# A change to a kernel

A Trainium2 kernel in raw Bass. Each change is traced through the code before it is run; then its result is given, and at the end why.

## The inputs

The reference program's inputs, by name, type and shape:

~~~text
x: float32 [32, 128, 128]
ctx_1024: float32 [32, 77, 128]
L0_xattn_Wq: float32 [128, 128]
L0_xattn_bq: float32 [128]
L0_xattn_Wk: float32 [128, 128]
L0_xattn_bk: float32 [128]
L0_xattn_Wv: float32 [128, 128]
L0_xattn_bv: float32 [128]
L0_xattn_Wo: float32 [128, 128]
L0_xattn_bo: float32 [128]
L0_ffn_Wg: float32 [8, 128]
L0_ffn_W1: float32 [8, 256, 128]
L0_ffn_b1: float32 [8, 256]
L0_ffn_W2: float32 [8, 256, 128]
L0_ffn_b2: float32 [8, 256]
L0_ffn_W3: float32 [8, 128, 256]
L0_ffn_b3: float32 [8, 128]
L1_xattn_Wq: float32 [128, 128]
L1_xattn_bq: float32 [128]
L1_xattn_Wk: float32 [128, 128]
L1_xattn_bk: float32 [128]
L1_xattn_Wv: float32 [128, 128]
L1_xattn_bv: float32 [128]
L1_xattn_Wp: float32 [128, 128]
L1_xattn_bp: float32 [128]
L1_ffn_rW: float32 [128, 8]
L1_ffn_rb: float32 [8]
L1_ffn_W1: float32 [8, 128, 512]
L1_ffn_b1: float32 [8, 512]
L1_ffn_W2: float32 [8, 512, 128]
L1_ffn_b2: float32 [8, 128]
L1_ffn_sW1: float32 [2, 128, 512]
L1_ffn_sb1: float32 [2, 512]
L1_ffn_sW2: float32 [2, 512, 128]
L1_ffn_sb2: float32 [2, 128]
~~~

## The kernel

This version passes the check below. Parts that the changes do not touch are left out, as marked.

~~~python
import numpy as np
import concourse.bass as bass
from concourse import mybir
from contextlib import ExitStack
F32 = mybir.dt.float32
F32R = mybir.dt.float32r
BF16 = mybir.dt.bfloat16
F16 = mybir.dt.float16
I32 = mybir.dt.int32
ALU = mybir.AluOpType
ACT = mybir.ActivationFunctionType
AX = mybir.AxisListType
P = 128
NT = 32
NK = 77
H = 16
DH = P // H
HG = 4
NG = H // HG
E = 8
TOPK = 2
NSH = 2
NPAIR = NT * TOPK
BLK = 256
NB = (NPAIR * P + E * (BLK - 1)) // BLK
# ... lines 26 to 34 left out
NWB = 5
NXR = 8
AHEAD = NXR - 2
NYB = 4
NQ = -(-2 * NB // NYB)
ROW = P + 2
NTOK = NT * P
PITCH = NTOK + BLK
ND = NB - TOPK * NTOK // BLK
NPAD = E + ND
GT = 4
NGRP = NT // GT
CT = GT
NCH = NT // CT
NPS = CT * TOPK
HALF = H // 2
SPAN = HALF * NK
NCK = -(-SPAN // P)
VB = 2 * 6 * 32
V_STAGE = 2 * GT * VB
KVC = P + 2 * H
NC1S = NSH * (F1 // P)
SCALE = float(1.0 / np.sqrt(np.float32(DH)))
EPS = 1e-5
BIG = 3.0e38
K_ID = 0
K_TRI = K_ID + P
K_PAIR = K_TRI + P
K_SAME = K_PAIR + P
K_BD = K_SAME + P
K_H16 = K_BD + P
K_H4 = K_H16 + H
K_REV = K_H4 + HG
K_LT = K_REV + E
K_LE = K_LT + E * E
K_TILE = K_LE + E * E
K_BASE = K_TILE + NB
K_N = K_BASE + E
D_X = GT * 6 * 32
D_N = D_X + GT * P
def constants():
    c = np.zeros((P, K_N), np.float32)
    i = np.arange(P)
    c[:, K_ID:K_TRI] = np.eye(P)
    c[:, K_TRI:K_PAIR] = i[:, None] < i[None, :]
    same = i[:, None] % E == i[None, :] % E
    c[:, K_PAIR:K_SAME] = same & (i[:, None] // E < i[None, :] // E)
    c[:, K_SAME:K_BD] = same
    c[:, K_BD:K_H16] = i[:, None] // DH == i[None, :] // DH
    c[:, K_H16:K_H4] = i[:, None] // DH == np.arange(H)
    c[:, K_H4:K_REV] = i[:, None] // DH % HG == np.arange(HG)
    e = np.arange(E)
# ... lines 87 to 93 stand in the diff
    return b % 3 + 2 * (b // 3)
def value_pieces():
    out = []
    for h in range(HALF):
        for c in range(NCK):
            f0, f1 = max(h * NK, c * P), min((h + 1) * NK, (c + 1) * P)
            if f0 < f1:
                b = 3 * (h // HG) + c - 2 * (h // HG)
                out.append((h, f0 - h * NK, f1 - h * NK, f0 - c * P, b * 32 + h % HG * DH))
    return out
NVP = len(value_pieces())
CX_FIRST, CX_MID, CX_LAST = range(2), range(2, 4), range(4, NGRP)
def spread_constants():
    c = np.zeros((P, D_N), np.float32)
    k, f = np.arange(P), np.arange(P)
    for t in range(GT):
        for b in range(6):
            for r in range(P):
                h = (P * chunk_of(b) + r) // NK
                if h // HG == b // 3:
                    at = (t * 6 + b) * 32 + t * HG + h % HG
                    c[r, [at, at + 16]] = 1.0
        src = 32 * (f // 32) + HG * t + f % 32 // DH
        c[:, D_X + t * P:D_X + (t + 1) * P] = k[:, None] == src[None, :]
    return c
def after(eng, sem, count):
    if isinstance(count, int) and count <= 0:
        return
    eng.wait_ge(sem, count)
def live(n):
    return 0 <= n < NGRP
W_K0 = 4
W_Q0 = W_K0 + P
W_HEAD = W_Q0 + P
W_V0 = W_HEAD
W_O0 = W_V0 + P
W_R0 = W_O0 + P
W_Q1 = W_R0 + E
# ... lines 132 to 136 left out
def build(nc, a, out):
    ctx = ExitStack()
    with ctx:
        sems = {}
        def S(name):
            if name not in sems:
                sems[name] = ctx.enter_context(nc.semaphore(name))
            return sems[name]
        def sb(name, shape, dt=F32):
            return ctx.enter_context(nc.sbuf_tensor(name, shape, dt))
        x_sb = sb("x_sb", [P, NT, P])
        xa = sb("xa", [P, NT, TOPK, ROW])
        ids = sb("ids", [P, NPAIR], I32)
        w_all = sb("w_all", [P, NWB * WMAX])
        w_blk = [w_all[:, i * WMAX:(i + 1) * WMAX] for i in range(NWB)]
        w_sh = sb("w_sh", [P, WSC])
        sb2 = sb("sb2", [P, 1])
        cst = sb("cst", [P, K_N])
# ... lines 155 to 161 left out
        tri = sb("tri", [P, P], BF16)
        pairm = sb("pairm", [P, P], BF16)
        same = sb("same", [P, P], BF16)
        ones_b = sb("ones_b", [P, 1], BF16)
        ones_row = sb("ones_row", [1, P])
        ident = cst[:, K_ID:K_TRI]
        kvm_all = sb("kvm_all", [P, NT * KVC])
        wide = [sb(f"wide{g}", [P, 512]) for g in range(NG)]
        smax = [sb(f"smax{i}", [P, 2 * HG]) for i in range(2)]
        sm = [sb(f"sm{i}", [P, NCK * P]) for i in range(2)]
        kf4 = sb("kf4", [P, GT * NK])
        rden = sb("rden", [P, P])
        rdx = sb("rdx", [P, GT * P])
        cxm = sb("cxm", [P, 3, GT * H])
        lent = [sb(f"lent{i}", [P, 1024])[:] for i in range(2)]
        lg = sb("lg", [P, NT, E])
        lg2 = sb("lg2", [P, CT, E])
        eqs = sb("eqs", [P, CT, E])
        top = sb("top", [P, TOPK, CT])
        first = sb("first", [P, TOPK, CT])
        high_ = [sb(f"high{i}", [P, CT], I32) for i in range(2)]
        oh = sb("oh", [P, NT, TOPK, E], BF16)
        delta = [sb(f"delta{i}", [P, CT]) for i in range(2)]
        exd = [sb(f"exd{i}", [P, CT]) for i in range(2)]
        wsum = sb("wsum", [P, CT])
        gate = [xa[:, :, c, P + 1:P + 2].rearrange("p t o -> p (t o)") for c in range(TOPK)]
        csum = sb("csum", [P, NCH, P], BF16)
        cnt = sb("cnt", [P, E])
        cnt_i = sb("cnt_i", [P, E], I32)
        til_i = sb("til_i", [P, E], I32)
        til = sb("til", [P, E])
        tmp64 = sb("tmp64", [P, 2, E, E])
        t_end = sb("t_end", [P, E])
        tail_i = sb("tail_i", [1, E], I32)
        tail = sb("tail", [1, E])
        eblk = sb("eblk", [1, NB])
        posn = sb("posn", [P, TOPK * CT, E])
        slot = sb("slot", [P, TOPK * CT])
# ... lines 200 to 207 stand in the diff
        hg = [sb(f"hg{i}", [P, NC0, BLK]) for i in range(2)]
        hT = [sb(f"hT{i}", [P, NC1, BLK]) for i in range(2)]
        ysb = [sb(f"ysb{i}", [P, 2, P]) for i in range(NYB)]
        xeT_all = sb("xeT_all", [P, NT * P])
        hS = [sb(f"hS{i}", [P, GT * P]) for i in range(4)]
        cxk = wide + hS
        yS = [sb(f"yS{i}", [P, GT * P]) for i in range(2)]
        ctx_all = xeT_all[:, 0:NT * NK]
        dcst = xeT_all[:, NT * NK:NT * NK + D_N]
        pT = [[w[:] for w in ws] for ws in (wide, hS)]
        kblk = [[b[i][:].rearrange("p c n -> p (c n)")[:, k * HG * NK:(k + 1) * HG * NK]
                 for b, k in ((hT, 0), (hT, 1), (hT, 2), (hg, 0))] for i in range(2)]
        qT4 = yS
        xn0, xnT0, oT0, xeT0 = lent[0][:, 0:512], lent[0][:, 512:1024], lent[1][:, 0:512], lent[1][:, 512:1024]
        xn4, xnT4 = (hT[0][:, 2 * i:2 * i + 2, :].rearrange("p c n -> p (c n)") for i in range(2))
        oT4 = hT[1][:, 0:2, :].rearrange("p c n -> p (c n)")
        qb4, e4, eT4, o4 = (w[:] for w in wide)
        fmax4 = sb("fmax4", [P, GT * H])
        frec4 = sb("frec4", [P, GT, 2 * H])
        bns = [sb(f"bns{w}", [P, GT, 6]) for w in range(2)]
        mv4 = [sb(f"mv4{w}", [P, GT, 2]) for w in range(2)]
        ve4 = [sb(f"ve4{w}", [P, GT]) for w in range(2)]
        rstd4 = [sb(f"rstd4{w}", [P, GT]) for w in range(2)]
        nmr4 = [sb(f"nmr4{w}", [P, GT]) for w in range(2)]
        ebase = sb("ebase", [P, GT])
        half4 = sb("half4", [P, GT])
        pairs = [ctx.enter_context(nc.psum_tensor(f"pair{i}", [P, 1024], F32)) for i in range(2)]
        high = [ctx.enter_context(nc.psum_tensor(f"bank{i}", [P, 512], F32)) for i in range(4, 8)]
        bank = [p[:, i * 512:(i + 1) * 512] for p in pairs for i in range(2)] + high
        nums = pairs[1][:].rearrange("p (t c) -> p t c", t=GT)
        xs_dram = [nc.dram_tensor(f"xs_sorted{l}", (E * PITCH + ND * BLK, ROW), F32).ap() for l in range(2)]
        y_dram = [nc.dram_tensor(f"y_tok{l}", (TOPK * NTOK + NPAD * BLK, P), F32).ap() for l in range(2)]
        block = ctx.enter_context(nc.Block())
        def vm(u, t):
            at = (GT * (u % 2) + t) * VB
            return w_all[:, at:at + VB]
        def value_stage(u):
            at = V_STAGE + u % 2 * GT * P
            return w_all[0:NK, at:at + GT * P]
# ... lines 247 to 251 left out
            return bank[6 + l]
        def chunk(w, c, n):
            return w[:, c * n:(c + 1) * n]
        @block.sync
        def _(sp):
            def inputs(t0, t1, name):
                sp.dma_start(x_sb[:, t0:t1, :], a["x"][t0:t1].rearrange("b s d -> s b d")).then_inc(S(name), 16)
            def row(i, n, name):
                sp.dma_start(bias[:, i, :], a[n].partition_broadcast(P)).then_inc(S(name), 16)
            def contexts(t0, t1, name):
                sp.dma_start(ctx_all[:, t0 * NK:t1 * NK].rearrange("d (t k) -> d t k", k=NK),
                             a["ctxT"][t0:t1].rearrange("t d k -> d t k")).then_inc(S(name), 16)
            inputs(0, GT, "x_in0")
            contexts(0, GT, "ctx_in0")
            sp.dma_start(wa[:, 0:W_HEAD], a["wa"][:, 0:W_HEAD]).then_inc(S("head_in"), 16)
            sp.dma_start(cst[:], a["cst"]).then_inc(S("cst_in"), 16)
            sp.dma_start(wa[:, W_HEAD:W_N], a["wa"][:, W_HEAD:W_N]).then_inc(S("wa_in"), 16)
            row(1, "bo0", "bias_in0")
            row(3, "bk1", "bias_in0")
            inputs(GT, 2 * GT, "x_in1")
            sp.dma_start(dcst, a["dcst"]).then_inc(S("dcst_in"), 16)
            contexts(GT, NT, "ctx_in")
            inputs(2 * GT, NT, "x_in")
            row(2, "bq1", "bias_in1")
            row(5, "bp1", "bias_in1")
            sp.dma_start(rb[:], a["rb"].partition_broadcast(P)).then_inc(S("bias_in1"), 16)
            def values(u):
                sp.wait_ge(S("v_kept"), u + 1)
                after(sp, S("pvn_done"), GT * (u - 1))
                at = GT * (u % 2) * VB
                blocks = w_all[:, at:at + GT * VB].rearrange("p (x c) -> p x c", c=VB // 2)
                stage = value_stage(u).rearrange("k (x c) -> k x c", c=P // 2)
                for h, k0, k1, r0, col in value_pieces():
                    sp.dma_start(blocks[r0:r0 + k1 - k0, :, col:col + DH], stage[k0:k1, :, h * DH:(h + 1) * DH])\
                        .then_inc(S("vm_ready"), 16)
            values(0)
            sp.dma_start(ids[:], a["ids"]).then_inc(S("ids_in"), 16)
            sp.dma_start(w_sh[:], a["ws"]).then_inc(S("ws_in"), 16)
# ... lines 290 to 296 stand in the diff
                wsrc = a[f"w{l}"]
                wc = (W0C, W1C)[l]
                def block_weights(u):
                    after(sp, S("y_sum"), u - NWB + 1)
                    b = u - l * NB
                    e = sp.value_load(e_i[0:1, 0, b:b + 1], min_val=0, max_val=E - 1)
                    sp.dma_start(w_blk[u % NWB][:, 0:wc], wsrc[bass.ds(e, 1)].rearrange("o p c -> p (o c)"))\
                        .then_inc(S(f"w_in{u % NWB}"), 16)
                def block_rows(u):
# ... lines 306 to 311 stand in the diff
                    r = sp.value_load(tail_i[0:1, k:k + 1], min_val=0, max_val=(E - 1) * PITCH + NTOK)
                    sp.dma_start(xs_dram[l][bass.ds(r, BLK), :], a["pads"][k]).then_inc(S("xs_padded"), 16)
                u0, u1 = l * NB, (l + 1) * NB
                sp.wait_ge(S("tails"), l + 1)
# ... lines 316 to 329 stand in the diff
                    if u + AHEAD < u1:
                        block_rows(u + AHEAD)
                sp.wait_ge(S("low_set"), l + 1)
                landed = [sp.value_load(low_i[0:1, k:k + 1], min_val=2 * 16, max_val=2 * 16 * NQ) for k in range(NYB)]
                for k in range(NYB):
                    sp.wait_ge(S(f"y_out{k}"), landed[k])
                results(l, 0, "low_in")
                for k in range(NYB):
                    sp.wait_ge(S(f"y_out{k}"), 2 * 16 * len(range(k, u1, NYB)))
                results(l, 1, "high_in")
            def results(l, c, name):
                for g in range(NGRP):
                    r = c * NTOK + g * GT * P
                    sp.dma_start(xa[:, GT * g:GT * (g + 1), c, 0:P],
                                 y_dram[l][r:r + GT * P, :].rearrange("(t p) d -> p t d", p=P))\
                        .then_inc(S(f"{name}{g}"), 16)
            routed(0)
            routed(1)
            for g in range(NGRP):
                sp.wait_ge(S("x_final"), g + 1)
                sp.dma_start(out[g * GT:(g + 1) * GT].rearrange("b s d -> s b d"),
                             x_sb[:, g * GT:(g + 1) * GT, :]).then_inc(S("stored"), 16)
            sp.wait_ge(S("stored"), 16 * NGRP)
        @block.gpsimd
        def _(pool):
            g = nc.gpsimd
            g.memset(half4[:], -0.5).then_inc(S("pool_const"), 1)
            g.memset(ebase[:], float(np.exp(1.0))).then_inc(S("pool_const"), 1)
            g.memset(ones_row[:], 1.0).then_inc(S("pool_const"), 1)
            g.memset(w_all[:, 0:2 * GT * VB], 0.0).then_inc(S("pool_const"), 1)
            for i in range(2):
                g.memset(sm[i][:, SPAN:NCK * P], 0.0).then_inc(S("pool_const"), 1)
            for i in range(2):
                g.memset(kvm_all[:].rearrange("p (t c) -> p t c", t=NT)[:, i::2, P:P + 1], 1.0).then_inc(S("pool_const"), 1)
            pool.wait_ge(S("pool_const"), 8)
            links = [0]
            def link(ins):
                links[0] += 1
                ins.then_inc(S("pool_link"), 1)
                pool.wait_ge(S("pool_link"), links[0])
            def inverse_std(l, w, name, u):
                pool.wait_ge(S(f"{name}_var"), NGRP * l + u + 1)
                if name == "ln" and l == 0:
                    after(pool, S("xn_ready0"), u)
                link(g.tensor_scalar(ve4[w][:], mv4[w][:, :, 1], EPS, None, ALU.add))
                link(g.tensor_tensor(rstd4[w][:], ve4[w][:], half4[:], ALU.pow))
                link(g.tensor_tensor(nmr4[w][:], mv4[w][:, :, 0], rstd4[w][:], ALU.mult))
                g.tensor_scalar(nmr4[w][:], nmr4[w][:], -1.0, None, ALU.mult).then_inc(S(f"{name}_norm"), 1)
            def gate_exp(l, c):
                k = NCH * l + c
                pool.wait_ge(S("delta"), k + 1)
                if k == 0:
                    pool.wait_ge(S("ids_in"), 16)
                hi, ts = high_[c % 2], slice(c * CT, (c + 1) * CT)
                to = ids[:].rearrange("p (t c) -> p t c", c=TOPK)
                for i, op in ((0, ALU.add), (1, ALU.subtract)):
                    g.tensor_tensor(xa[:, ts, i, P].bitcast(I32), to[:, ts, i], hi[:], op).then_inc(S("ids_set"), 1)
                g.tensor_tensor(exd[c % 2][:], ebase[:], delta[c % 2][:], ALU.pow).then_inc(S("gexp"), 1)
            def scatter(l, c, a_, b):
                pool.wait_ge(S("slots"), NCH * l + c + 1)
                pool.wait_ge(S("ids_set"), TOPK * (NCH * l + c + 1))
                for j in range(a_, b):
                    i = NPS * c + j
                    g.indirect_dma_start(xs_dram[l], bass.IndirectOffsetOnAxis(ap=slot_i[:, i:i + 1], axis=0),
                                         xa[:, GT * c + j // TOPK, j % TOPK, :], None).then_inc(S(f"rows{l}"), 16)
            def attention0():
                def residual_bias(u):
                    pool.wait_ge(S("xn_ready0"), u + 1)
                    pool.wait_ge(S("bias0_ready"), 1)
                    xg = x_sb[:, GT * u:GT * (u + 1), :]
                    g.tensor_tensor(xg, xg, bias[:, 0, :].unsqueeze(1).to_broadcast([P, GT, P]), ALU.add)\
                        .then_inc(S("x_bias0"), 1)
                def keys(u):
                    pool.wait_ge(S("kf_ready"), u + 1)
                    after(pool, S("s_done"), 2 * GT * (u - 1))
                    for t in range(GT):
                        last = g.tensor_tensor(kblk[u % 2][t].rearrange("p (h k) -> p h k", h=HG),
                                               kf4[:, t * NK:(t + 1) * NK].unsqueeze(1).to_broadcast([P, HG, NK]),
                                               cst[:, K_H4:K_REV].unsqueeze(2).to_broadcast([P, HG, NK]), ALU.mult)
                    last.then_inc(S("kblk_ready"), 1)
                for v in range(-1, NGRP + 3):
                    if live(v - 3):
                        scatter(0, v - 3, 0, 2)
                    if live(v + 1):
                        inverse_std(0, 0, "ln", v + 1)
                    if live(v - 3):
                        scatter(0, v - 3, 2, 4)
                    if live(v - 1):
                        residual_bias(v - 1)
                    if v == -1:
                        pool.wait_ge(S("cst_in"), 16)
                    if live(v + 1):
                        keys(v + 1)
                    if v == -1:
                        g.tensor_copy(kvm_all[:].rearrange("p (t c) -> p t c", t=NT)[:, :, P + H:KVC],
                                      cst[:, K_H16:K_H4].unsqueeze(1).to_broadcast([P, NT, H])).then_inc(S("kvm_const"), 1)
                    if live(v - 3):
                        scatter(0, v - 3, 4, 6)
                        if v == NGRP:
                            scatter(0, v - 3, 6, NPS)
                    if live(v - 2):
                        gate_exp(0, v - 2)
                    if live(v - 3) and v != NGRP:
                        scatter(0, v - 3, 6, NPS)
                    if live(v - 1):
                        inverse_std(0, 1, "lne", v - 1)
            def attention1():
                for u in range(-2, NGRP + 2):
                    if live(u + 1):
                        inverse_std(1, 0, "ln", u + 1)
                    if live(u - 2):
                        scatter(1, u - 2, 3, NPS)
                    if live(u - 1):
                        gate_exp(1, u - 1)
                        scatter(1, u - 1, 0, 3)
                    if live(u):
                        inverse_std(1, 1, "lne", u)
            def results(l):
                for u in range(l * NB, (l + 1) * NB):
                    pool.wait_ge(S("y_ready"), u + 1)
                    for t in range(2):
                        g.indirect_dma_start(y_dram[l], bass.IndirectOffsetOnAxis(
                            ap=xr[u % NXR][:, t, P:P + 1].bitcast(I32), axis=0), ysb[u % NYB][:, t, :], None)\
                            .then_inc(S(f"y_out{u % NYB}"), 16)
            attention0()
            results(0)
            attention1()
            results(1)
        @block.scalar
        def _(act):
            s_ = nc.scalar
            act.wait_ge(S("pool_const"), 8)
            act.wait_ge(S("head_in"), 16)
            def copy_out(dst, src):
                return s_.activation(dst, src, ACT.Copy)
            def normed(w, t, dst, src):
                return s_.activation(dst, src, ACT.Identity, bias=nmr4[w][:, t:t + 1], scale=rstd4[w][:, t:t + 1])
            def keep_input(l, u):
                act.wait_ge(S("lne_norm"), NGRP * l + u + 1)
                for t in range(GT):
                    last = normed(1, t, xa[:, GT * u + t, :, 0:P],
                                  x_sb[:, GT * u + t, :].unsqueeze(1).to_broadcast([P, TOPK, P]))
                last.then_inc(S(f"xe_ready{l}"), 1)
            def norm_input(l, u, dst):
                act.wait_ge(S("ln_norm"), NGRP * l + u + 1)
                for t in range(GT):
                    last = normed(0, t, dst[:, t * P:(t + 1) * P], x_sb[:, GT * u + t, :])
                last.then_inc(S(f"xn_ready{l}"), 1)
            def context_values(g):
                act.wait_ge(S("cx_vals"), g + 1)
                copy_out(kvm(g)[0:NK, :, 0:P], bank[2 + g % 2][0:NK, :].rearrange("k (t d) -> k t d", t=GT))\
                    .then_inc(S("cx_v"), 1)
            def context_exp(g):
                act.wait_ge(S("cx_sub"), g + 1)
                s_.activation(cxk[g][0:NK, :], cxk[g][0:NK, :], ACT.Exp).then_inc(S("cx_exp"), 1)
            def attention0():
                def exps(T, gs):
                    for gr in gs:
                        G = NG * T + gr
                        act.wait_ge(S("t_done"), G + 1)
                        after(act, S("pvd_done"), T - 1)
                        after(act, S("pvn_done"), T - 1)
                        n = unit_columns(gr)
                        s_.activation(pT[T % 2][gr][:, 0:n], bank[2 + gr % 2][:, 0:n], ACT.Exp, scale=SCALE)\
                            .then_inc(S("exp_done"), 1)
                def kept_turned(u):
                    act.wait_ge(S("xeT_done0"), u + 1)
                    copy_out(xeT0, bank[6][:]).then_inc(S("xeT_ready0"), 1)
# ... lines 498 to 517 left out
                for T in range(-GT, NT + 2 * GT):
# ... lines 519 to 521 left out
                    if T == NT + 1:
# ... lines 523 to 546 left out
            def routed(l):
                nc_ = (NC0, NC1)[l]
                bcol = (B0, B1)[l]
                def up(u):
                    k, w = u % 2, w_blk[u % NWB]
                    for c in range(nc_):
                        src = chunk(bank[2 * k + c // 2], c % 2, BLK)
# ... lines 554 to 562 left out
                for u in range(l * NB, (l + 1) * NB):
# ... lines 564 to 613 left out
        def _(dve):
            v = nc.vector
            links = [0]
            def link(ins):
                links[0] += 1
                ins.then_inc(S("route"), 1)
                dve.wait_ge(S("route"), links[0])
            def choose(l, c, k):
                ts = slice(c * CT, (c + 1) * CT)
                def over_e(ap):
                    return ap.unsqueeze(2).to_broadcast([P, CT, E])
                rev = cst[:, K_REV:K_LT].unsqueeze(1).to_broadcast([P, CT, E])
# ... lines 626 to 628 left out
                else:
                    src = lg2[:]
                    link(v.scalar_tensor_tensor(src, oh[:, ts, 0, :], -BIG, lg[:, ts, :], ALU.mult, ALU.add))
                link(v.reduce_max(top[:, k, :], src, AX.X))
                link(v.tensor_tensor(eqs[:], src, over_e(top[:, k, :]), ALU.is_equal))
                link(v.tensor_tensor(eqs[:], eqs[:], rev, ALU.mult))
                link(v.reduce_max(first[:, k, :], eqs[:], AX.X))
                link(v.tensor_tensor(oh[:, ts, k, :], rev, over_e(first[:, k, :]), ALU.is_equal))
                if k == 1:
                    after(dve, S("gexp"), NCH * l + c - 1)
                    link(v.tensor_tensor(delta[c % 2][:], top[:, 1, :], top[:, 0, :], ALU.subtract))
                    link(v.tensor_tensor(top[:, 0, :], first[:, 0, :], first[:, 1, :], ALU.is_lt))
                    v.tensor_scalar(high_[c % 2][:], top[:, 0, :], float(NTOK), None, ALU.mult).then_inc(S("delta"), 1)
            def sums(l, c):
                n = NPS * E
                dve.wait_ge(S("colsum"), NCH * l + c + 1)
                v.tensor_copy(csum[0:n, c, :], rank_bank(l)[0:n, 0:1].to_broadcast([n, P])).then_inc(S("csum"), 1)
            def slots(l, c):
                ct = CT
                n = NPS
                ts = slice(c * ct, (c + 1) * ct)
                ex = exd[c % 2][:, 0:ct]
                after(dve, S("slots"), NCH * l + c)
                dve.wait_ge(S("gexp"), NCH * l + c + 1)
                link(v.tensor_scalar(wsum[:, 0:ct], ex, 1.0, None, ALU.add))
                link(v.reciprocal(gate[0][:, ts], wsum[:, 0:ct]))
                link(v.tensor_tensor(gate[1][:, ts], ex, gate[0][:, ts], ALU.mult))
                dve.wait_ge(S("ranks"), NCH * l + c + 1)
                link(v.tensor_tensor(posn[:, 0:n, :], rank_bank(l)[:, 0:n * E].rearrange("p (c e) -> p c e", e=E),
                                     cst[:, K_BASE:K_N].unsqueeze(1).to_broadcast([P, n, E]), ALU.add))
                link(v.tensor_tensor(posn[:, 0:n, :], posn[:, 0:n, :], oh[:, ts, :, :].rearrange("p t c e -> p (t c) e"),
                                     ALU.mult))
                link(v.reduce_sum(slot[:, 0:n], posn[:, 0:n, :], AX.X))
                v.tensor_copy(slot_i[:, c * n:(c + 1) * n], slot[:, 0:n]).then_inc(S("slots"), 1)
            def region_tails(l):
                dve.wait_ge(S("counts"), l + 1)
                link(v.tensor_tensor(tail[:], bank[4 - l][0:1, 0:E], cst[0:1, K_BASE:K_N], ALU.add))
                v.tensor_copy(tail_i[:], tail[:]).then_inc(S("tails"), 1)
            def block_list(l):
                link(v.tensor_scalar(cnt[:], bank[4 - l][:, 0:E], float(BLK - 1), None, ALU.add))
                link(v.tensor_copy(cnt_i[:], cnt[:]))
                link(v.tensor_single_scalar(til_i[:], cnt_i[:], 8, ALU.arith_shift_right))
                link(v.tensor_copy(til[:], til_i[:]))
                tb = til[:].unsqueeze(1).to_broadcast([P, E, E])
# ... lines 673 to 689 stand in the diff
                low = eacc[:, 0:NYB]
# ... lines 691 to 697 stand in the diff
                v.tensor_copy(low_i[:], low).then_inc(S("low_set"), 1)
            def routed(l):
                bcol = B0 + NC0
                ycol = (B0 + 2 * NC0, B1 + NC1)[l]
                def copy_x(u):
                    dve.wait_ge(S("xT_done"), u + 1)
                    after(dve, S("up_done"), 2 * (u - 1))
                    v.tensor_copy(xT[u % 2][:], bank[6][:, 0:BLK]).then_inc(S("xT_ready"), 1)
                def gated(u):
                    k, w = u % 2, w_blk[u % NWB]
                    for c in range(NC0):
                        dve.wait_ge(S("silu_done"), NC0 * u + c + 1)
                        dve.wait_ge(S("up_done"), 2 * u + 2)
                        after(dve, S("down_done"), u - 1)
                        v.scalar_tensor_tensor(hT[k][:, c, :], chunk(bank[2 * k + 1], c, BLK),
                                               w[:, bcol + c:bcol + c + 1], hg[k][:, c, :], ALU.add, ALU.mult)\
                            .then_inc(S("h_ready"), 1)
                def outputs(u):
                    y = ysb[u % NYB]
                    dve.wait_ge(S("down_done"), u + 1)
                    after(dve, S(f"y_out{u % NYB}"), 2 * 16 * (u // NYB))
                    v.tensor_tensor(y[:], bank[4 + u % 2][:, 0:BLK].rearrange("p (t d) -> p t d", t=2),
                                    w_blk[u % NWB][:, ycol:ycol + P].unsqueeze(1).to_broadcast([P, 2, P]), ALU.add)\
                        .then_inc(S("y_sum"), 1)
                    dve.wait_ge(S("y_sum"), u + 1)
                    v.tensor_tensor(y[:], y[:], xr[u % NXR][:, :, P + 1:P + 2].to_broadcast([P, 2, P]), ALU.mult)\
                        .then_inc(S("y_ready"), 1)
                u0, u1 = l * NB, (l + 1) * NB
                copy_x(u0)
                for u in range(u0, u1 + 2):
                    if u + 1 < u1:
                        copy_x(u + 1)
                    if u >= u0 + 2:
                        outputs(u - 2)
                    if u < u1 and l == 0:
                        gated(u)
                    if l == 0 and u < 3 * NGRP:
                        context_soft(*divmod(u, 3))
            def shared_add(g):
                dve.wait_ge(S("sT_done"), g + 1)
                xg = x_sb[:, GT * g:GT * (g + 1), :].rearrange("p t d -> p (t d)")
                v.tensor_tensor(xg, xg, bank[7][:], ALU.add).then_inc(S("sx_added"), 1)
            def combine(l, g, c, done):
                dve.wait_ge(S(("low_in", "high_in")[c] + str(g)), 16 * (l + 1))
                xg = x_sb[:, GT * g:GT * (g + 1), :]
                v.tensor_tensor(xg, xg, xa[:, GT * g:GT * (g + 1), c, 0:P], ALU.add).then_inc(S(done), 1)
# ... lines 744 to 754 left out
            def context_shift(g):
# ... lines 756 to 758 left out
                link(v.reduce_max(cxm[0:NK, 0, :], k, AX.X))
                v.tensor_tensor(heads(cxk[g][0:NK, :]), k, cxm[0:NK, 0, :].unsqueeze(2).to_broadcast([NK, GT * H, DH]),
                                ALU.subtract).then_inc(S("cx_sub"), 1)
            def context_soft(g, step):
                cx = heads(cxk[g][0:NK, :])
                if step == 0:
                    dve.wait_ge(S("cx_exp"), g + 1)
                    after(dve, S("cx_soft"), g)
                    link(v.reduce_sum(cxm[0:NK, 1, :], cx, AX.X))
                if step == 1:
                    link(v.reciprocal(cxm[0:NK, 2, :], cxm[0:NK, 1, :]))
                if step == 2:
                    v.tensor_tensor(cx, cx, cxm[0:NK, 2, :].unsqueeze(2).to_broadcast([NK, GT * H, DH]), ALU.mult)\
                        .then_inc(S("cx_soft"), 1)
            def context_kept(g):
# ... lines 774 to 777 left out
                v.tensor_tensor(kv[:, :, :, 0:P], got[:, :, :, 0:P],
                                cst[:, K_BD:K_H16].unsqueeze(1).unsqueeze(1).to_broadcast([P, 2, 2, P]), ALU.mult)
                v.tensor_tensor(kv[:, :, :, P:P + H],
                                cst[:, K_H16:K_H4].unsqueeze(1).unsqueeze(1).to_broadcast([P, 2, 2, H]),
                                got[:, :, :, P:P + 1].to_broadcast([P, 2, 2, H]), ALU.mult).then_inc(S("kvm_ready"), 1)
            def attention0():
# ... lines 784 to 786 left out
                def score_max(T, ab):
                    dve.wait_ge(S("s_done"), 2 * T + ab + 1)
                    link(v.reduce_max(smax[ab][:].rearrange("q (b h) -> q b h", b=2), score(ab), AX.X))
                def score_sub(T, ab):
                    after(dve, S("t_done"), NG * (T - 1) + 2 * ab + 2)
                    v.tensor_tensor(sm[ab][:, 0:SPAN].rearrange("q (b h k) -> q b h k", b=2, k=NK), score(ab),
                                    smax[ab][:].rearrange("q (b h) -> q b h", b=2).unsqueeze(3)
                                    .to_broadcast([P, 2, HG, NK]), ALU.subtract).then_inc(S("s_sub"), 1)
                def tiles(u):
# ... lines 796 to 804 left out
                def output(u):
                    dve.wait_ge(S("rdx_ready"), u + 1)
                    dve.wait_ge(S("pvn_done"), GT * (u + 1))
                    v.tensor_tensor(oT0, bank[4][:], rdx[:], ALU.mult).then_inc(S("o_ready0"), 1)
                def residual(u):
                    dve.wait_ge(S("proj_done0"), u + 1)
                    dve.wait_ge(S("x_bias0"), u + 1)
                    v.tensor_tensor(tiles(u), tiles(u), bank[6][:].rearrange("p (t d) -> p t d", t=GT), ALU.add)\
# ... lines 813 to 841 left out
                v.tensor_copy(tri[:], cst[:, K_TRI:K_PAIR]).then_inc(S("dve_const"), 1)
                v.tensor_copy(pairm[:], cst[:, K_PAIR:K_SAME]).then_inc(S("dve_const"), 1)
                v.tensor_copy(same[:], cst[:, K_SAME:K_BD]).then_inc(S("dve_const"), 1)
                dve.wait_ge(S("head_in"), 16)
                v.tensor_copy(rden[:], qk_col[:, 2:3].to_broadcast([P, P])).then_inc(S("bv_wide"), 1)
                dve.wait_ge(S("kvm_const"), 1)
                for T in range(-GT, NT + 2 * GT):
# ... lines 849 to 857 left out
                    if T == NT:
                        for g in CX_FIRST:
                            context_shift(g)
                    if T == NT + GT:
                        for g in CX_MID:
                            context_shift(g)
                        v.tensor_copy(rden[:], qk_col[:, 3:4].to_broadcast([P, P])).then_inc(S("bv_wide"), 1)
                    if T == -2:
                        dve.wait_ge(S("bv_done"), 1)
                        dve.wait_ge(S("bias_in0"), 32)
                        v.tensor_tensor(bias[:, 0, :], bank[6][:, 0:P], bias[:, 1, :], ALU.add)\
# ... lines 869 to 876 left out
                v.tensor_tensor(bias[:, 5, :], bank[7][:, 0:P], bias[:, 5, :], ALU.add).then_inc(S("bias1_ready"), 1)
# ... lines 878 to 883 left out
            link(v.tensor_tensor(sb2[:], w_sh[:, sbc:sbc + 1], w_sh[:, sbc + 1:sbc + 2], ALU.add))
            v.tensor_scalar(sb2[:], sb2[:], 1.0 / NSH, None, ALU.mult).then_inc(S("sb2_ready"), 1)
            def attention1():
                def over_d(ap):
                    return ap.unsqueeze(2).to_broadcast([P, GT * H, DH])
                def tiles(u):
# ... lines 890 to 894 left out
                def with_bias(u):
                    dve.wait_ge(S("xn_ready1"), u + 1)
                    v.tensor_tensor(tiles(u), tiles(u), bias[:, 5, :].unsqueeze(1).to_broadcast([P, GT, P]), ALU.add)\
                        .then_inc(S("x_bias1"), 1)
                def query(u):
                    dve.wait_ge(S("q1_done"), u + 1)
                    link(v.tensor_tensor(qb4.rearrange("p (t d) -> p t d", t=GT),
                                         bank[1][:].rearrange("p (t d) -> p t d", t=GT),
                                         bias[:, 2, :].unsqueeze(1).to_broadcast([P, GT, P]), ALU.add))
                    link(v.reduce_max(fmax4[:], heads(qb4), AX.X))
                    v.tensor_tensor(heads(qb4), heads(qb4), over_d(fmax4[:]), ALU.subtract).then_inc(S("f_sub"), 1)
                def logits(u):
                    dve.wait_ge(S("logit_done1"), u + 1)
                    link(v.tensor_tensor(lg[:, GT * u:GT * (u + 1), :],
                                         bank[1][:, 0:GT * E].rearrange("p (t e) -> p t e", e=E),
                                         rb[:].unsqueeze(1).to_broadcast([P, GT, E]), ALU.add))
                def output(u):
                    def by_tile(ap):
                        return ap.rearrange("p (t h d) -> p t h d", t=GT, d=DH)
                    def over(a, b):
                        return frec4[:, :, a:b].unsqueeze(3).to_broadcast([P, GT, H, DH])
                    dve.wait_ge(S("num_done1"), u + 1)
                    link(v.reciprocal(frec4[:], nums[:, :, P:KVC]))
                    v.tensor_tensor(by_tile(o4), nums[:, :, 0:P].rearrange("p t (h d) -> p t h d", d=DH), over(0, H),
                                    ALU.mult)
                    link(v.tensor_tensor(by_tile(e4), by_tile(e4), over(H, 2 * H), ALU.mult))
                    v.tensor_tensor(o4, o4, e4, ALU.add).then_inc(S("o_ready1"), 1)
                def residual(u):
                    dve.wait_ge(S("proj_done1"), u + 1)
                    dve.wait_ge(S("x_bias1"), u + 1)
                    v.tensor_tensor(tiles(u), tiles(u), bank[1][:].rearrange("p (t d) -> p t d", t=GT), ALU.add)\
# ... lines 926 to 965 left out
        def _(pe):
# ... lines 967 to 991 left out
            def context_values(g):
                after(pe, S("cx_v"), g - 1)
                for t in range(GT):
                    at = (GT * g + t) * NK
                    last = one(bank[2 + g % 2][0:NK, t * P:(t + 1) * P], ctx_all[:, at:at + NK], wv1)
                last.then_inc(S("cx_vals"), 1)
            def context_keys(g):
                after(pe, S("cx_sub"), g - 1)
                mm(bank[g % 2][0:NK, :], ones_row[:, 0:NK], bias[0:1, 3, :].unsqueeze(1).to_broadcast([1, GT, P]),
                   start=True, stop=False)
                for t in range(GT):
                    at = (GT * g + t) * NK
                    last = mm(bank[g % 2][0:NK, t * P:(t + 1) * P], ctx_all[:, at:at + NK], wk1,
                              start=False, stop=(t == GT - 1))
                last.then_inc(S("cx_keys"), 1)
            def context_product(g):
                pe.wait_ge(S("cx_soft"), g + 1)
                after(pe, S("kvm_ready"), g - 1)
                for t in range(GT):
                    at = t // 2 * 512 + t % 2 * (P + 1)
                    last = one(pairs[g % 2][:, at:at + P + 1], cxk[g][0:NK, t * P:(t + 1) * P],
                               kvm(g)[0:NK, t, 0:P + 1])
                last.then_inc(S("kvp_done"), 1)
            def attention0():
# ... lines 1016 to 1042 left out
                def weighted(T):
# ... lines 1044 to 1048 left out
                    for i in range(3):
                        for gr in range(NG):
                            r = slice(32 * gr, 32 * gr + 32)
                            at = (gr * 3 + i) * 32
                            last = mm(tile(bank[4], t)[r, :], vm(u, t)[:, at:at + 32], weights_of(T, gr, i),
                                      start=(i == 0), stop=(i == 2))
                    last.then_inc(S("pvn_done"), 1)
                def summed(T):
# ... lines 1057 to 1062 left out
                    for i in range(3):
                        for gr in range(NG):
                            r = slice(32 * gr, 32 * gr + 32)
                            at = (t * 6 + gr % 2 * 3 + i) * 32
                            last = mm(bank[5][r, 0:P], dcst[:, at:at + 32], weights_of(T, gr, i),
# ... lines 1068 to 1093 left out
                def values(u):
# ... lines 1095 to 1097 left out
                    for t in range(GT):
                        at = (GT * u + t) * NK
                        last = one(tile(bank[7], t)[0:NK, :], ctx_all[:, at:at + NK], wv0)
# ... lines 1101 to 1115 left out
                for T in range(-GT, NT + 2 * GT):
# ... lines 1117 to 1130 left out
                    if 0 < T <= NT and s > 1:
                        weighted(T - 1)
                    if 0 < T <= NT and s == 0:
                        summed(T - 1)
                    if 0 <= T + 1 < NT:
# ... lines 1136 to 1138 left out
                    if 0 < T <= NT and s <= 1:
                        weighted(T - 1)
                    if 0 < T <= NT and s > 0:
                        summed(T - 1)
                    if T == NT:
                        pe.wait_ge(S("s_sub"), 2 * NT)
# ... lines 1145 to 1149 left out
                    if T == NT:
                        for g in CX_FIRST:
                            context_values(g)
                    if T == NT + GT:
# ... lines 1154 to 1167 left out
                    if T == NT + GT - 1:
# ... lines 1169 to 1177 left out
            def routed(l):
                nc_ = (NC0, NC1)[l]
                nu = UP // P
                u0, u1 = l * NB, (l + 1) * NB
                def h_count(u):
                    return NC0 * NB * l + nc_ * (u - u0)
# ... lines 1184 to 1189 left out
                def up(u):
                    k, w = u % 2, w_blk[u % NWB]
                    pe.wait_ge(S("xT_ready"), u + 1)
                    pe.wait_ge(S(f"w_in{u % NWB}"), 16 * (u // NWB + 1))
                    after(pe, S("h_ready"), h_count(max(u - 1, u0)))
                    for c in range(nu):
                        last = one(chunk(bank[2 * k + c // 2], c % 2, BLK), chunk(w, c, P), xT[k][:])
                        if c % 2 == 1:
                            last.then_inc(S("up_done"), 1)
                def down(u):
                    k, w = u % 2, w_blk[u % NWB]
# ... lines 1201 to 1207 left out
                turn_x(u0)
                for u in range(u0, u1 + 1):
# ... lines 1210 to 1213 left out
                    if u > u0:
# ... lines 1215 to 1220 left out
            pe.wait_ge(S("h_ready"), NC0 * NB)
# ... lines 1222 to 1335 left out
def kernel(**inputs):
    import concourse.bacc as _bacc
    from concourse.bass_utils import run_bass_kernel_spmd as _run
    i = {k: np.asarray(v) for k, v in inputs.items()}
# ... lines 1340 to 1342 left out
    def rows(v):
        return np.broadcast_to(v[:, None, :], (E, P, P))
# ... lines 1345 to 1347 left out
    w0 = np.concatenate([i[M0 + "W1"].transpose(0, 2, 1), i[M0 + "W2"].transpose(0, 2, 1),
                         halves(i[M0 + "W3"].transpose(0, 2, 1)),
                         cols(i[M0 + "b1"]), cols(i[M0 + "b2"]), rows(i[M0 + "b3"])], axis=2)
    w1 = np.concatenate([i[M1 + "W1"], halves(i[M1 + "W2"]), cols(i[M1 + "b1"]), rows(i[M1 + "b2"])], axis=2)
    ws = np.concatenate([np.concatenate([i[M1 + "sW1"][s], halves(i[M1 + "sW2"])[s]], axis=1) for s in range(NSH)]
                        + [cols(i[M1 + "sb1"])[s] for s in range(NSH)]
                        + [cols(i[M1 + "sb2"])[s] for s in range(NSH)], axis=1)
    wa = np.concatenate([i[n][:, None] for n in (A0 + "bq", A0 + "bk", A0 + "bv", A1 + "bv")]
                        + [i[A0 + "Wk"].T, i[A0 + "Wq"].T, i[A0 + "Wv"].T, i[A0 + "Wo"].T, i[M0 + "Wg"].T]
                        + [i[A1 + "Wq"].T, i[A1 + "Wk"].T, i[A1 + "Wv"].T, i[A1 + "Wp"].T, i[M1 + "rW"]], axis=1)
    pp, tt, cc = np.ogrid[:P, :NT, :TOPK]
    ids = (cc * NTOK + tt * P + pp).reshape(P, -1).astype(np.int32)
    pads = np.zeros((NPAD, BLK, ROW), np.float32)
    pads[:, :, P] = (TOPK * NTOK + np.arange(NPAD * BLK, dtype=np.int32).reshape(NPAD, BLK)).view(np.float32)
    arrays = {
        "x": i["x"], "ids": ids, "pads": pads, "ctxT": i["ctx_1024"].transpose(0, 2, 1), "cst": constants(), "dcst": spread_constants(), "w0": w0, "w1": w1,
# ... lines 1364 to 1366 left out
    arrays = {"in_" + k: np.ascontiguousarray(v) for k, v in arrays.items()}
# ... lines 1368 to 1370 left out
    out = nc.dram_tensor("out", (NT, P, P), F32, kind="ExternalOutput").ap()
# ... lines 1372 to 1374 left out
~~~

## The check

Each version is built for the chip and then run in the instruction-level simulator with its race detector on. The run must end, and the outputs must be finite and agree with the reference within bounds. A version can fail by a data race, a semaphore race, a deadlock, NaN or inf, wrong values, a read of memory that it has not written, or a refusal by the build. The simulator fills memory that was never written with NaN and refuses most reads of bytes that still belong to an earlier tile.

## Change 1, to the kernel above

~~~diff
--- before.py
+++ after.py
@@ -87,7 +87,7 @@
     c[:, K_REV:K_LT] = E - e
     c[:, K_LT:K_LE] = (e[None, :] < e[:, None]).reshape(-1)
     c[:, K_LE:K_TILE] = (e[None, :] <= e[:, None]).reshape(-1)
-    c[:, K_TILE:K_BASE] = np.arange(NB)
+    c[:, K_TILE:K_BASE] = np.arange(NB) - NB
     c[:, K_BASE:] = PITCH * e
     return c
 def chunk_of(b):
@@ -200,8 +200,10 @@
         slot_i = sb("slot_i", [P, NPAIR], I32)
         ecmp = sb("ecmp", [1, NB, E])
         eacc = sb("eacc", [1, NB])
-        e_i = sb("e_i", [1, 2, NB], I32)
-        erow = sb("erow", [1, 2, NB])
+        e_i = sb("e_i", [1, 3, NB], I32)
+        erow = sb("erow", [1, 3, NB])
+        tiles = sb("tiles", [1, NB])
+        pad_b = sb("pad_b", [1, NB])
         low_i = sb("low_i", [1, NYB], I32)
         xr = [sb(f"xr{i}", [P, 2, ROW]) for i in range(NXR)]
         xT = [sb(f"xT{i}", [P, BLK]) for i in range(2)]
@@ -290,7 +292,7 @@
             for l in range(2):
                 for k in range(ND):
                     r = E * PITCH + k * BLK
-                    sp.dma_start(xs_dram[l][r:r + BLK, :], a["pads"][E + k]).then_inc(S("xs_padded"), 16)
+                    sp.dma_start(xs_dram[l][r:r + BLK, :], a["pads"][E + k]).then_inc(S("blocks_padded"), 16)
             for u in range(1, NGRP):
                 values(u)
             def routed(l):
@@ -306,6 +308,11 @@
                     after(sp, S(f"y_out{u % NYB}"), 2 * 16 * ((u - NXR) // NYB + 1))
                     b = u - l * NB
                     r = sp.value_load(e_i[0:1, 1, b:b + 1], min_val=0, max_val=E * PITCH + (ND - 1) * BLK)
+                    if b < ND:
+                        landed = sp.value_load(e_i[0:1, 2, b:b + 1], min_val=16, max_val=TOPK * 16 * NT)
+                        sp.wait_ge(S(f"rows{l}"), landed)
+                    if b == ND:
+                        sp.wait_ge(S(f"rows{l}"), TOPK * 16 * NT)
                     sp.dma_start(xr[u % NXR][:], xs_dram[l][bass.ds(r, BLK), :].rearrange("(p t) d -> p t d", t=2))\
                         .then_inc(S(f"xr_in{u % NXR}"), 16)
                 def tail_rows(k):
@@ -316,14 +323,12 @@
                 for k in range(E):
                     tail_rows(k)
                 sp.wait_ge(S("emap"), l + 1)
-                for u in range(u0, u0 + 2):
-                    block_weights(u)
-                sp.wait_ge(S(f"rows{l}"), TOPK * 16 * NT)
-                sp.wait_ge(S("xs_padded"), 16 * (2 * ND + (l + 1) * E))
+                sp.wait_ge(S("blocks_padded"), 16 * 2 * ND)
+                sp.wait_ge(S("xs_padded"), 16 * (l + 1) * E)
                 for k in range(AHEAD):
+                    if k < NWB:
+                        block_weights(u0 + k)
                     block_rows(u0 + k)
-                    if 2 <= k + 1 < NWB:
-                        block_weights(u0 + k + 1)
                 for u in range(u0, u1):
                     if u + NWB < u1:
                         block_weights(u + NWB)
@@ -673,17 +678,22 @@
                 link(v.tensor_tensor(tmp64[:, 0], tb, cst[:, K_LE:K_LE + E * E].rearrange("p (a b) -> p a b", a=E),
                                      ALU.mult))
                 link(v.reduce_sum(t_end[:], tmp64[:, 0], AX.X))
-                tiles = cst[0:1, K_TILE:K_TILE + NB]
+                link(v.tensor_tensor(tiles[:], cst[0:1, K_TILE:K_TILE + NB], t_end[0:1, E - 1:E].to_broadcast([1, NB]),
+                                     ALU.add))
                 link(v.tensor_tensor(ecmp[:], t_end[0:1, :].unsqueeze(1).to_broadcast([1, NB, E]),
-                                     tiles.unsqueeze(2).to_broadcast([1, NB, E]), ALU.is_le))
-                link(v.reduce_sum(eacc[:], ecmp[:], AX.X))
+                                     tiles[:].unsqueeze(2).to_broadcast([1, NB, E]), ALU.is_le))
+                link(v.reduce_sum(erow[:, 0, :], ecmp[:], AX.X))
                 link(v.tensor_tensor(ecmp[:], ecmp[:], til[0:1, :].unsqueeze(1).to_broadcast([1, NB, E]), ALU.mult))
                 link(v.reduce_sum(eblk[:], ecmp[:], AX.X))
-                link(v.tensor_tensor(eblk[:], tiles, eblk[:], ALU.subtract))
+                link(v.tensor_tensor(eblk[:], tiles[:], eblk[:], ALU.subtract))
                 link(v.tensor_scalar(eblk[:], eblk[:], float(BLK), None, ALU.mult))
-                link(v.tensor_scalar(erow[:, 1, :], eacc[:], float(PITCH), None, ALU.mult))
+                link(v.tensor_scalar(pad_b[:], tiles[:], 0.0, None, ALU.is_lt))
+                link(v.tensor_scalar(erow[:, 1, :], erow[:, 0, :], float(PITCH), None, ALU.mult))
                 link(v.tensor_tensor(erow[:, 1, :], erow[:, 1, :], eblk[:], ALU.add))
-                link(v.tensor_scalar(erow[:, 0, :], eacc[:], float(E - 1), None, ALU.min))
+                link(v.scalar_tensor_tensor(erow[:, 1, :], pad_b[:], float(E * PITCH + ND * BLK), erow[:, 1, :],
+                                            ALU.mult, ALU.add))
+                link(v.tensor_scalar(erow[:, 2, :], pad_b[:], float(16 - TOPK * 16 * NT), float(TOPK * 16 * NT),
+                                     ALU.mult, ALU.add))
                 v.tensor_copy(e_i[:], erow[:]).then_inc(S("emap"), 1)
                 at = l * NB
                 below = ecmp[:].rearrange("p b e -> p (b e)")[:, 0:NYB * NQ]
@@ -691,7 +701,7 @@
                 link(v.memset(below, 0.0))
                 if l == 1:
                     link(v.memset(below[:, 0:NB], 1.0))
-                link(v.tensor_tensor(below[:, at:at + NB], tiles, t_end[0:1, E - 2:E - 1].to_broadcast([1, NB]),
+                link(v.tensor_tensor(below[:, at:at + NB], tiles[:], t_end[0:1, E - 2:E - 1].to_broadcast([1, NB]),
                                      ALU.is_lt))
                 link(v.reduce_sum(low, below.rearrange("p (j k) -> p k j", k=NYB), AX.X))
                 link(v.tensor_scalar(low, low, float(2 * 16), None, ALU.mult))
~~~

### Trace

1. The diff, hunk by hunk.
   - `constants`: `K_TILE` becomes `arange(NB) - NB`.
   - Buffers: `e_i` and `erow` grow from 2 to 3 rows; new `tiles` and `pad_b`, each `[1, NB]`.
   - SP dump blocks: the increment moves from `xs_padded` to `blocks_padded`.
   - `block_rows`: for `b < ND`, a register wait on `rows{l}` with `landed` from `e_i` row 2; for `b == ND`, a wait for `TOPK * 16 * NT`.
   - SP prologue: the full `rows{l}` wait goes; the padding waits are split; weights and rows interleave over `k`.
   - `block_list` (DVE): `tiles` is computed at run time; expert, row offset and row-wait count go to `erow` rows 0, 1, 2.
   - `below`: compares `tiles[:]` instead of the constant.

2. Constants. NPAIR = 64, so NB = (8192 + 2040) // 256 = 39. ND = 39 - 32 = 7, PITCH = 4352, E*PITCH = 34816, NQ = 20. With T = `t_end[E-1]` between 32 and 39, `tiles[b]` = b - 39 + T. There are 39 - T padding blocks, 0 to 7 of them, and they now come first. Every b >= 7 has a tile >= 0, so the `b == ND` split fits.

3. Does the map stay in range? Take T = 36. For b = 0, tile = -3: no `t_end` is <= -3, so the expert is 0, `eblk` = -768, and the row is 0 - 768 + 34816 + 1792 = 35840, which is dump block 4. For b = 2, tile -1 gives 36352 = 34816 + 6*256, exactly `max_val`. For b = 3, tile 0 is the first real block. For b = 38, tile 35 < T, so at most seven `t_end` values are <= it and the expert is at most 7; the removed `min` is not needed. All values are exact in fp32. This closes.

4. Row 2: padding gives 16 - 1024 + 1024 = 16; a real block gives 1024. Both lie within `min_val=16` and `max_val=1024`. All three rows of `erow` are written before `v.tensor_copy(e_i[:], erow[:])`, each behind `link`. `tiles` and `pad_b` are written and linked before their reads. The operands are SBUF fp32 on partition 0, so legal for DVE. `def tiles(u)` in the attention functions is a local name and does not touch `block_list`. The growth is 4 × 156 = 624 bytes per partition, which is small.

5. Does the `low` count still hold? Blocks with tile < `t_end[E-2]` are still a prefix of b, now with padding in front. `choose` sends the smaller expert index to the low half, so expert 7 never writes there. Layer 1 still fills the first 39 entries with 1. `low_i` counts per `k` stay prefix counts of `y_out{k}`. This closes.

6. Weights. `block_weights(u0 + k)` for k = 0..4 now precedes the rows wait. `w_all` also held `vm` and the value stage. Does `emap` follow their last reads? `output(u)` waits for `pvn_done` at `GT * (u + 1)`, 32 for the last group; the counts of the last chunk need that output's logits, and `emap` needs the counts. For u = 0..4 the `y_sum` count is not positive; for u = 39..43 it is 35..39, all produced in layer 0. Closed by data dependence.

7. Padding waits. `blocks_padded` waits for 16*14 = 224, everything ever issued on it. `xs_padded` waits for 128 in layer 0 and 256 in layer 1, everything issued by then. Both are complete totals and admit one meaning.

8. Deadlock? A real b in the prologue waits for 1024 on `rows{l}`. Pool issues all 64 scatters in `attention0` or `attention1`, before `results(l)`; they need `slots`, `ids_set` and no routed block. In layer 1's prologue, `y_out` counts are at most 2*16*((44 - 8)//4 + 1), inside layer 0's work. No cycle.

9. The register wait of 16 on `rows{l}`. The producer is `scatter`: `.then_inc(S(f"rows{l}"), 16)` on each of NPS = 8 DMAs per chunk, 8 chunks, 64 DMAs. What orders one scatter's completion before another's? Between them Pool waits only on `slots`, `ids_set`, `delta` and the norm semaphores; none is a wait on `rows{l}`. So many DMAs are open on one semaphore.

10. Which increment meets 16? The Trainium skill's DMA page says DMAs on one queue are not ordered in completion, that each of 16 engines posts its own +1, and that two DMAs in flight sharing a semaphore let a count fill from either one. So 16 may come from scatter 0, from scatter 1, or from parts of several. The old wait for 1024 took all 64 and was unambiguous. The new wait can be met by different increments.

11. Do other partial waits resemble it and stay clean? `y_out{k}` in SP's `routed` also uses a register count, but `outputs(u)` waits for `2 * 16 * (u // NYB)` before the next pair on that slot can become ready, so each prefix is closed first. `xr_in`, `w_in`, `low_in{g}` are split per slot or group. `rows{l}` has no such guard.

12. Is data damaged by it? The padding block reads rows at or above 34816 + 7*256 - 1792 = 34816, written by dump DMAs already awaited through `blocks_padded`. Scatters write below E*PITCH. So the address ranges are disjoint and the wait of 16 protects nothing; the values would stay right. Real blocks take 1024, so they see all rows. Overwriting of `xa` by `results(l, 0, ...)` follows the 1024 wait of b = 7 on the same SP queue.

13. Does the path run? It needs T < 39. The padding totals 256*(T - 32); T = 39 would require nearly full padding in all experts, so with ordinary routing a few leading blocks take 16.

14. A further place: a padding block can now reach PE before the last scatters end. `turn_x` feeds `bank[6]`, which `copy_x` reads, and the last `slots(0, 7)` reads `rank_bank(0)`. Formerly the full rows wait ordered these. Whether `slots(0, 7)` stands before `block_list(0)` on DVE is in lines left out, as are `turn_x`'s own waits; nothing is concluded from it.

15. Weighing. The arithmetic, bounds, weights and queue order hold. The one fault visible in printed lines is `sp.wait_ge(S(f"rows{l}"), landed)` with `landed` = 16 against up to 64 unordered increments, met at the first padding block of layer 0. The possible `bank[6]` overlap would be a data race but rests on unseen lines. The forecast is a semaphore race; a pass remains possible if the detector treats Pool's scatters as finishing in queue order or ignores a wait already exceeded.

Verdict before the run: it fails with a semaphore race (chance of passing: 36 in 100).

### Result

The version failed with a semaphore race.

~~~text
SemaphoreRace: SP (I-13699) waits for semaphore $123 rows0 >= 16, which can be met by Pool (I-3133) (incremented it to 16) and also by Pool (I-3538) (incremented it to 1024): on hardware the wait may pass after either.
~~~

## Trying a fix

Steps 9 and 10 found it: SP's `landed` of 16 on `rows0` counts I-3133, the first scatter, while I-3538, reaching 1024, is ordered after neither that wait nor I-3133. Pool must order later scatters after the first, in both layers; padding rows may still load early.

~~~diff
--- before.py
+++ after.py
@@ -396,4 +396,6 @@
                 for j in range(a_, b):
                     i = NPS * c + j
+                    if i == 1:
+                        pool.wait_ge(S(f"rows{l}"), 16)
                     g.indirect_dma_start(xs_dram[l], bass.IndirectOffsetOnAxis(ap=slot_i[:, i:i + 1], axis=0),
                                          xa[:, GT * c + j // TOPK, j % TOPK, :], None).then_inc(S(f"rows{l}"), 16)
~~~

With `i == 1` reached once per layer, only scatter 0 can bring `rows{l}` to 16, and the other 63 follow it; the total stays 1024. Pool waits on a DMA already issued, so no cycle arises. The risk is step 14: a padding block may reach `bank[6]` while the last `slots` still reads ranks, which the semaphore race may have hidden. Disjoint addresses keep `xs_dram` clean. Chance of passing: 72 in 100.

The patched version passed the check.

The pass confirms that ordering 63 scatters behind the first makes the count of 16 unambiguous in the simulator; the patched version was not run on a chip. The patch cures the fault with a real wait. It gives up the overlap between a layer's first scatter and its later ones. The feared `bank[6]` race did not appear, though the order there rests on left-out lines.

## Why change 1 failed

For DMAs in flight on one semaphore, a wait for at least a count is unambiguous only if each increment it did not count is ordered after the wait or after the increments it counted. The Trainium skill's DMA page gives the ground: two DMAs in flight on one semaphore let either fill the count. The starting kernel waited for the full 1024 before any row read, so no uncounted increment remained.

On a chip (not run) the loose wait would harm nothing: padding reads rows from 34816 to below 36608, already awaited through `blocks_padded`, while scatters write below 34816. Real blocks wait for all 1024.

The trace in hindsight. Steps 9 and 10 decided it, and the message bears them out. Step 9 is false in "Pool waits only on `slots`, `ids_set`, `delta` and the norm semaphores": between layer 0 scatters Pool also waits on `xn_ready0`, `bias0_ready`, `kf_ready`, `s_done` and `pool_link`; none is `rows0`, so the finding holds. Step 14 rests on left-out lines; the patched version still lets padding pass before the last scatters end, and its pass shows no `bank[6]` race in the simulator. Step 6 is too broad in saying that the weights for k = 0..4 precede the rows wait: in the SP loop only block 0's weights precede the first rows wait, and each later load follows the previous block's `block_rows`; its conclusion holds, since all come after the `emap` wait. The pass also bears out, for the routing that was run, what steps 3 to 8 conclude. Step 8's "no routed block" holds only for blocks of the scatters' own layer: Pool runs `results(0)` before `attention1`, so layer 1's scatters follow layer 0's blocks, which do not wait for them; its conclusion holds.

To carry over. When a full-count wait on a semaphore shared by many in-flight DMAs becomes a smaller or register-held count, check that each increment it does not count is ordered after the wait or after the increments it counts, even if the data behind the wait needs no protection.
